# GNN segment-sum: one-hot building per quad of edge tiles, its two hand-off semaphores, and the loading of quad bounds

A Trainium2 kernel in raw Bass, reviewed for correctness before it was run.

## The reference

~~~python
import numpy as np
import jax
import jax.numpy as jnp
def _softmax(x, axis=-1):
    return jax.nn.softmax(x, axis=axis)
def _gelu(x):
    return jax.nn.gelu(x, approximate=True)
def _silu(x):
    return jax.nn.silu(x)
def _sigmoid(x):
    return jax.nn.sigmoid(x)
def _layernorm(x, axis=-1, eps=1e-05):
    m = jnp.mean(x, axis=axis, keepdims=True)
    v = jnp.var(x, axis=axis, keepdims=True)
    return (x - m) / jnp.sqrt(v + eps)
def _scatter_add(tgt, idx, src, axis=0):
    return tgt.at[idx].add(src)
def _segment_sum(src, seg, n):
    return jax.ops.segment_sum(src, seg, n)
kernel_name = 'mk_gps_d1_gnn_r8_efc6e2'
def setup_inputs(seed: int=0):
    np.random.seed(seed)
    _w = jnp.asarray
    def _rec_inputs():
        import jax
        import jax.numpy as jnp
        _gk = jax.random.key(seed)
        x = -0.0003713 + 1 * jax.random.normal(jax.random.fold_in(_gk, 1), (12500, 256), jnp.float32)
        src = jax.random.randint(jax.random.fold_in(_gk, 2), (200000,), 0, 12500, jnp.int32)
        dst = jnp.minimum((12500 * jax.random.uniform(jax.random.fold_in(_gk, 3), (200000,)) ** 2.0).astype(jnp.int32), 99999)
        _o = jnp.argsort(dst, stable=True)
        src = src[_o]
        dst = dst[_o]
        return (x, src, dst)
    x, src, dst = _rec_inputs()
    def _L0_gnn_setup():
        import jax, jax.numpy as jnp
        import numpy as np
        N_NODES = 6250
        N_EDGES = 100000
        D_IN = 256
        D_HID = 256
        LEAKY_SLOPE = 0.01
        def _sage_conv(x, src, dst, Wl, bl, Wr, num_nodes):
            msg = x[src]
            s = jax.ops.segment_sum(msg, dst, num_segments=num_nodes)
            cnt = jax.ops.segment_sum(jnp.ones((msg.shape[0],), x.dtype), dst, num_segments=num_nodes)
            agg = s / jnp.maximum(cnt, 1.0)[:, None]
            return agg @ Wl.T + bl + x @ Wr.T
        key = jax.random.key(seed)
        ks = jax.random.split(key, 12)
        sc = 1.0 / np.sqrt(D_HID)
        inp = {'x': jax.random.normal(ks[0], (N_NODES, D_IN), jnp.float32), 'edge_index': jax.random.randint(ks[1], (2, N_EDGES), 0, N_NODES, jnp.int64)}
        i = 2
        for l in range(3):
            inp[f'Wl{l}'] = jax.random.normal(ks[i], (D_HID, D_HID), jnp.float32) * sc
            i += 1
            inp[f'bl{l}'] = jax.random.normal(ks[i], (D_HID,), jnp.float32) * sc
            i += 1
            inp[f'Wr{l}'] = jax.random.normal(ks[i], (D_HID, D_HID), jnp.float32) * sc
            i += 1
        return inp
    _L0_gnn_all = _L0_gnn_setup()
    _L0_gnn_in = {k: v for k, v in _L0_gnn_all.items() if k in ('Wl0', 'bl0', 'Wr0', 'Wl1', 'bl1', 'Wr1', 'Wl2', 'bl2', 'Wr2')}
    del _L0_gnn_all
    def _L0_mix_setup():
        import jax, jax.numpy as jnp
        import numpy as np
        HEADS = 4
        DIM_HEAD = 32
        key = jax.random.key(seed)
        k1, k2, k3 = jax.random.split(key, 3)
        B, L, D = (16, 1024, 256)
        hidden = HEADS * DIM_HEAD
        x = jax.random.normal(k1, (B, L, D), dtype=jnp.float32)
        W_qkv = jax.random.normal(k2, (D, 3 * hidden), dtype=jnp.float32) * D ** (-0.5)
        W_out = jax.random.normal(k3, (hidden, D), dtype=jnp.float32) * hidden ** (-0.5)
        b_out = jnp.zeros((D,), dtype=jnp.float32)
        return {'x': x, 'W_qkv': W_qkv, 'W_out': W_out, 'b_out': b_out}
    _L0_mix_all = _L0_mix_setup()
    _L0_mix_in = {k: v for k, v in _L0_mix_all.items() if k in ('W_qkv', 'W_out', 'b_out')}
    del _L0_mix_all
    def _L0_ffn_setup():
        import jax, jax.numpy as jnp
        import numpy as np
        NUM_EXPERTS = 8
        TOP_K = 2
        B, S, D = (8, 1024, 256)
        def _moe(tokens, router_w, w1, b1, w2, b2):
            N = tokens.shape[0]
            E = router_w.shape[0]
            logits = tokens.astype(jnp.float32) @ router_w.astype(jnp.float32).T
            probs = jax.nn.softmax(logits, axis=-1)
            rw, re = jax.lax.top_k(probs, TOP_K)
            if TOP_K > 1:
                rw = rw / jnp.maximum(rw.sum(-1, keepdims=True), 1e-12)
            rw = rw.astype(tokens.dtype)
            combine = jnp.zeros((N, E), tokens.dtype).at[jnp.arange(N)[:, None], re].set(rw)
            out = tokens
            for e in range(E):
                h = jax.nn.gelu(tokens @ w1[e] + b1[e], approximate=False)
                y = h @ w2[e] + b2[e]
                out = out + combine[:, e:e + 1] * y
            return out
        key = jax.random.key(seed)
        ks = jax.random.split(key, 4)
        scale = 1.0 / np.sqrt(D).astype(np.float32)
        return {'input_embeddings': jax.random.normal(ks[0], (B, S, D), jnp.float32), 'router_w': jax.random.normal(ks[1], (NUM_EXPERTS, D), jnp.float32) * scale, 'w1': jax.random.normal(ks[2], (NUM_EXPERTS, D, D), jnp.float32) * scale, 'b1': jnp.zeros((NUM_EXPERTS, D), jnp.float32), 'w2': jax.random.normal(ks[3], (NUM_EXPERTS, D, D), jnp.float32) * scale, 'b2': jnp.zeros((NUM_EXPERTS, D), jnp.float32)}
    _L0_ffn_all = _L0_ffn_setup()
    _L0_ffn_in = {k: v for k, v in _L0_ffn_all.items() if k in ('router_w', 'w1', 'b1', 'w2', 'b2')}
    del _L0_ffn_all
    return {'x': x, 'src': src, 'dst': dst, 'L0_gnn_Wl0': _L0_gnn_in['Wl0'], 'L0_gnn_bl0': _L0_gnn_in['bl0'], 'L0_gnn_Wr0': _L0_gnn_in['Wr0'], 'L0_gnn_Wl1': _L0_gnn_in['Wl1'], 'L0_gnn_bl1': _L0_gnn_in['bl1'], 'L0_gnn_Wr1': _L0_gnn_in['Wr1'], 'L0_gnn_Wl2': _L0_gnn_in['Wl2'], 'L0_gnn_bl2': _L0_gnn_in['bl2'], 'L0_gnn_Wr2': _L0_gnn_in['Wr2'], 'L0_mix_W_qkv': _L0_mix_in['W_qkv'], 'L0_mix_W_out': _L0_mix_in['W_out'], 'L0_mix_b_out': _L0_mix_in['b_out'], 'L0_ffn_router_w': _L0_ffn_in['router_w'], 'L0_ffn_w1': _L0_ffn_in['w1'], 'L0_ffn_b1': _L0_ffn_in['b1'], 'L0_ffn_w2': _L0_ffn_in['w2'], 'L0_ffn_b2': _L0_ffn_in['b2']}
def reference(x, src, dst, L0_gnn_Wl0, L0_gnn_bl0, L0_gnn_Wr0, L0_gnn_Wl1, L0_gnn_bl1, L0_gnn_Wr1, L0_gnn_Wl2, L0_gnn_bl2, L0_gnn_Wr2, L0_mix_W_qkv, L0_mix_W_out, L0_mix_b_out, L0_ffn_router_w, L0_ffn_w1, L0_ffn_b1, L0_ffn_w2, L0_ffn_b2):
    import jax
    import jax.numpy as jnp
    def _L0_gnn_ref(x, edge_index, Wl0, bl0, Wr0, Wl1, bl1, Wr1, Wl2, bl2, Wr2):
        import jax, jax.numpy as jnp
        import numpy as np
        N_NODES = 6250
        N_EDGES = 100000
        D_IN = 256
        D_HID = 256
        LEAKY_SLOPE = 0.01
        def _sage_conv(x, src, dst, Wl, bl, Wr, num_nodes):
            msg = x[src]
            s = jax.ops.segment_sum(msg, dst, num_segments=num_nodes)
            cnt = jax.ops.segment_sum(jnp.ones((msg.shape[0],), x.dtype), dst, num_segments=num_nodes)
            agg = s / jnp.maximum(cnt, 1.0)[:, None]
            return agg @ Wl.T + bl + x @ Wr.T
        src, dst = (edge_index[0], edge_index[1])
        n = x.shape[0]
        h = _sage_conv(x, src, dst, Wl0, bl0, Wr0, n)
        h = jax.nn.leaky_relu(h, LEAKY_SLOPE)
        h = _sage_conv(h, src, dst, Wl1, bl1, Wr1, n)
        h = jax.nn.leaky_relu(h, LEAKY_SLOPE)
        h = _sage_conv(h, src, dst, Wl2, bl2, Wr2, n)
        return jax.nn.log_softmax(h, axis=1)
    def _L0_mix_ref(x, W_qkv, W_out, b_out):
        import jax, jax.numpy as jnp
        import numpy as np
        HEADS = 4
        DIM_HEAD = 32
        B, L, D = x.shape
        scale = DIM_HEAD ** (-0.5)
        qkv = jnp.einsum('bld,df->blf', x, W_qkv)
        qkv = qkv.reshape(B, L, 3, HEADS, DIM_HEAD)
        q = jnp.transpose(qkv[:, :, 0], (0, 2, 1, 3)) * scale
        k = jax.nn.softmax(jnp.transpose(qkv[:, :, 1], (0, 2, 1, 3)), axis=2)
        v = jnp.transpose(qkv[:, :, 2], (0, 2, 1, 3))
        context = jnp.einsum('bhld,bhle->bhde', k, v)
        out = jnp.einsum('bhde,bhld->bhle', context, q)
        out = jnp.transpose(out, (0, 2, 1, 3)).reshape(B, L, HEADS * DIM_HEAD)
        return jnp.einsum('blf,fd->bld', out, W_out) + b_out
    def _L0_ffn_ref(input_embeddings, router_w, w1, b1, w2, b2):
        import jax, jax.numpy as jnp
        import numpy as np
        NUM_EXPERTS = 8
        TOP_K = 2
        B, S, D = (8, 1024, 256)
        def _moe(tokens, router_w, w1, b1, w2, b2):
            N = tokens.shape[0]
            E = router_w.shape[0]
            logits = tokens.astype(jnp.float32) @ router_w.astype(jnp.float32).T
            probs = jax.nn.softmax(logits, axis=-1)
            rw, re = jax.lax.top_k(probs, TOP_K)
            if TOP_K > 1:
                rw = rw / jnp.maximum(rw.sum(-1, keepdims=True), 1e-12)
            rw = rw.astype(tokens.dtype)
            combine = jnp.zeros((N, E), tokens.dtype).at[jnp.arange(N)[:, None], re].set(rw)
            out = tokens
            for e in range(E):
                h = jax.nn.gelu(tokens @ w1[e] + b1[e], approximate=False)
                y = h @ w2[e] + b2[e]
                out = out + combine[:, e:e + 1] * y
            return out
        b, s, d = input_embeddings.shape
        tokens = input_embeddings.reshape(b * s, d)
        return _moe(tokens, router_w, w1, b1, w2, b2).reshape(b, s, d)
    edge_index = jnp.stack([src, dst])
    xn = _layernorm(x, axis=-1)
    x = x + _L0_gnn_ref(xn, edge_index, L0_gnn_Wl0, L0_gnn_bl0, L0_gnn_Wr0, L0_gnn_Wl1, L0_gnn_bl1, L0_gnn_Wr1, L0_gnn_Wl2, L0_gnn_bl2, L0_gnn_Wr2) + _L0_mix_ref(xn[None], L0_mix_W_qkv, L0_mix_W_out, L0_mix_b_out)[0]
    x = x + _L0_ffn_ref(_layernorm(x, axis=-1)[None], L0_ffn_router_w, L0_ffn_w1, L0_ffn_b1, L0_ffn_w2, L0_ffn_b2)[0]
    return x
_drawn_inputs = setup_inputs
def setup_inputs(seed=0):
    import zlib
    import numpy as np
    out = dict(_drawn_inputs(seed))
    spreads = {'L0_mix_b_out': (0.0, 0.1), 'L0_ffn_b1': (0.0, 0.8), 'L0_ffn_b2': (0.0, 0.67)}
    factors = {'L0_gnn_bl0': 3.611, 'L0_gnn_bl1': 2.818}
    for name, (base, spread) in spreads.items():
        noise = np.random.default_rng([zlib.crc32(name.encode()), seed]).standard_normal(out[name].shape)
        drawn = base * np.exp(spread * noise) if base else spread * noise
        out[name] = jnp.asarray(drawn.astype(out[name].dtype))
    for name, factor in factors.items():
        out[name] = (out[name] * factor).astype(out[name].dtype)
    return out
~~~

## The kernel before

This version passed the check below.

Parts that the change does not touch are left out, as marked.

~~~python
from contextlib import ExitStack
import concourse.bass as bass
from concourse import mybir
F32 = mybir.dt.float32
F32R = mybir.dt.float32r
I32 = mybir.dt.int32
U32 = mybir.dt.uint32
BF16 = mybir.dt.bfloat16
ALU = mybir.AluOpType
ACT = mybir.ActivationFunctionType
AX = mybir.AxisListType.X
N, E, D = 12500, 200000, 256
P = 128
NB = (N + P - 1) // P
LAST = N - (NB - 1) * P
NP = NB * P
NT = (E + P - 1) // P
NQ = (NT + 3) // 4
NG = (4 * NQ + P - 1) // P
RING = 4
STEPS = NQ + NB - 1
NSB = (NB + 3) // 4
NE = 8
EPS = 1e-5
QSCALE = 32 ** -0.5
NKM = 25
NPAIR = NB // 2
X1_AT, NORM_AT, TURN_AT, ROUTE_AT, COMB_AT, BIAS_AT, MOE_AT, OUT_AT = 5, 7, 8, 10, 11, 12, 11, 16
def pair_at(b, t):
    r = b - t
    u = 2 * (r // 4) + r % 4
    return [u] if r >= 0 and r % 4 < 2 and u < NPAIR else []
def super_at(b, t):
    r = b - t
    return [r // 4] if r >= 0 and r % 4 == 0 and r // 4 < NSB else []
def blocks_of(s):
    return range(4 * s, min(4 * s + 4, NB))
def cols(s):
    return min(512, NP - 512 * s)
def kv_of_slot(b):
    lo, hi = NKM + 1, NB
    if not lo <= b < hi:
        return range(0)
    n = hi - lo
    return range((b - lo) * NB // n, (b - lo + 1) * NB // n)
def gps_kernel(nc, x, src, dst, wl0, bl0, wr0, wl1, bl1, wr1, wl2, bl2, wr2,
               wqkv, wout, bout, rw, w1, b1, w2, b2, out):
    wl, bl, wr = (wl0, wl1, wl2), (bl0, bl1, bl2), (wr0, wr1, wr2)
    with ExitStack() as ctx:
        def sb(name, shape, dt=F32):
            return ctx.enter_context(nc.sbuf_tensor(name, shape, dt))
        def sem(name):
            return ctx.enter_context(nc.semaphore(name))
        def sems(name, n):
            return [sem(f"{name}{i}") for i in range(n)]
        yz = [nc.dram_tensor(f"yz{i}", (2, NP, D), F32, kind="Internal").ap() for i in range(3)]
        yr = nc.dram_tensor("yr", (NP, 2 * D), F32, kind="Internal").ap()
        xmd = nc.dram_tensor("xmd", (NP, D), F32, kind="Internal").ap()
        rwT = sb("rwT", [P, 2, NE])
        rwh = sb("rwh", [P, 2, NE], F32R)
        rwl = sb("rwl", [P, 2, NE], F32R)
        b1T = sb("b1T", [P, 2 * NE])
        b2s = sb("b2s", [NE, D])
        ident = sb("ident", [P, P])
        iot = sb("iot", [P, P])
        thr = sb("thr", [P, 1])
        ones = sb("ones", [1, P])
        zz = sb("zz", [1, 512], BF16)
        idx = sb("idx", [P, NG * P], I32)
        dstT = sb("dstT", [P, NG * P])
        qf = sb("qf", [P, 4])
        qtab = sb("qtab", [P, 1], I32)
        zt = sb("zt", [P, 3, D])
        st6 = sb("st6", [P, 6])
        mv = sb("mv", [P, 2, 2])
        va = sb("va", [P, 2])
        ra = sb("ra", [P, 2])
        rb = sb("rb", [P, 2])
        rs = sb("rs", [P, 4])
        rc = sb("rc", [P, NB])
        cn = sb("cn", [P, 1])
        kmx = sb("kmx", [P, NSB])
        gm = sb("gm", [P, 1])
        neg = sb("neg", [1, P])
        rz = sb("rz", [P, 1])
        nm = sb("nm", [P, 8])
        mx = sb("mx", [P, 8])
        se = sb("se", [P, 8])
        lse = sb("lse", [P, 8])
        cc = sb("cc", [P, 4])
        junk = sb("junk", [P, D])
        lg = sb("lg", [P, 4, NE])
        mx8 = sb("mx8", [P, 4, 8])
        ix8 = sb("ix8", [P, 4, 8], U32)
        ixf = sb("ixf", [P, 4, 2])
        df = sb("df", [P, 4])
        ef = sb("ef", [P, 4])
        wsum = sb("wsum", [P, 4])
        wt = sb("wt", [P, 2, 4])
        c0 = sb("c0", [P, 4, NE])
        c1 = sb("c1", [P, 4, NE])
        comb = sb("comb", [P, 16, NE])
        cT = sb("cT", [NE, 4, P])
        mv3 = sb("mv3", [P, 8, 2])
        va3 = sb("va3", [P, 8])
        ra3 = sb("ra3", [P, 8])
        rb3 = sb("rb3", [P, 8])
        rs3 = sb("rs3", [P, 4, 4])
        with ExitStack() as first:
            def early(name, shape, dt=F32):
                return first.enter_context(nc.sbuf_tensor(name, shape, dt))
            big = early("big", [P, 2 * NP])
            with nc.sbuf_tensor("raw", [P, 2, NG, P], I32) as raw:
                pass
            wlr = early("wlr", [P, 3, 2, 512])
            wqT = early("wqT", [P, D])
            wqs = early("wqs", [P, 2, 384])
            wos = early("wos", [P, D])
            mp = early("mp", [P, 2, D])
            wraw = early("wraw", [P, 2, D])
            ring = early("ring", [P, 4 * RING, 264])
            oh = early("oh", [P, 4 * RING, P])
            xb = early("xb", [P, 4, D])
            hT = early("hT", [P, 2, 2, P])
# ... lines 125 to 137 left out
            yst = early("yst", [P, 4, 512])
            tt = early("tt", [P, 2, D])
        xnT = big[:, :].rearrange("p (k n) -> p k n", k=2)
        rawf = big[:, 2 * NP - 2 * NG * P:2 * NP].rearrange("p (s g n) -> p s g n", s=2, g=NG)
        ring3 = sb("ring3", [P, 4 * RING, 2 * D], F32R)
        oh3 = sb("oh3", [P, 4 * RING, P], F32R)
        w1h = sb("w1h", [P, NE, 2, D], F32R)
        w1l = sb("w1l", [P, NE, 2, D], F32R)
        w2h = sb("w2h", [P, NE, 2, D], F32R)
        w2l = sb("w2l", [P, NE, 2, D], F32R)
        tnh = sb("tnh", [P, 2, 2, 512], F32R)
        tnl = sb("tnl", [P, 2, 2, 512], F32R)
        hgh = sb("hgh", [P, 2, 2, 512], F32R)
        hgl = sb("hgl", [P, 2, 2, 512], F32R)
        gg = sb("gg", [P, 2, 512])
        acc = sb("acc", [P, 16, D])
        tt3 = sb("tt3", [P, 6, D])
        xmt = sb("xmt", [P, 4, D])
        tn3 = sb("tn3", [P, 4, D])
        ps = [ctx.enter_context(nc.psum_tensor(f"ps{i}", [P, 512], F32)) for i in range(8)]
        S = ps[0:2]
        YZ = ps[3:5]
        KV = [ps[5], ps[7]]
        MIX = ps[5]
        CTX = ps[6]
        MS = ps[7]
        SU = [ps[6], ps[7]]
        H = ps[3:5]
        Y = ps[5:7]
        s_raw, s_pad, s_cst = sem("s_raw"), sem("s_pad"), sem("s_cst")
        s_w1 = sems("s_w1", 2)
        s_wr, s_cw = sems("s_wr", 1)[0], sem("s_cw")
        d_cv, p_su, d_su, d_q, p_f0, d_ch = (sem(n) for n in ("d_cv", "p_su", "d_su", "d_q", "p_f0", "d_ch"))
        s_x, s_st, s_z, s_xs, s_xl, s_o, s_yr = (sems(n, k) for n, k in (("s_x", 4), ("s_st", 4), ("s_z", 3), ("s_xs", 2), ("s_xl", 4), ("s_o", 4), ("s_yr", 3)))
        s_g = sems("s_g", RING)
        rel, soh, smm = sem("rel"), sem("soh"), sem("smm")
        p_S, d_ev, d_h, p_T, a_T, p_Y, a_Y, d_Z = (sem(n) for n in ("p_S", "d_ev", "d_h", "p_T", "a_T", "p_Y", "a_Y", "d_Z"))
        p_km, d_km, d_gm, p_gm, a_neg, p_kv, a_ek, a_vx, p_cx = (sem(n) for n in (
            "p_km", "d_km", "d_gm", "p_gm", "a_neg", "p_kv", "a_ek", "a_vx", "p_cx"))
        d_bd, p_f1, a_f1, p_f2, a_f2, p_f3, a_f3, p_mix, d_mix = (sem(n) for n in (
            "d_bd", "p_f1", "a_f1", "p_f2", "a_f2", "p_f3", "a_f3", "p_mix", "d_mix"))
        d_nm, a_se, a_ln, d_x1, d_tn, p_T3, a_T3, p_rt, d_df, a_df, d_cb, p_cb, a_cT, p_b2, d_b2 = (sem(n) for n in (
            "d_nm", "a_se", "a_ln", "d_x1", "d_tn", "p_T3", "a_T3", "p_rt", "d_df", "a_df", "d_cb", "p_cb", "a_cT", "p_b2", "d_b2"))
        d_va, a_r0, a_rs, d_lg = (sem(n) for n in ("d_va", "a_r0", "a_rs", "d_lg"))
        a_yh, d_yl, a_wh, d_wl, d_tl, a_gh, d_gl = (sem(n) for n in ("a_yh", "d_yl", "a_wh", "d_wl", "d_tl", "a_gh", "d_gl"))
        p_H, a_G, p_Yd, d_acc = (sem(n) for n in ("p_H", "a_G", "p_Yd", "d_acc"))
        mats = [(wl[l] if h == 0 else wr[l], l, h) for l in range(3) for h in range(2)]
        jobs = [("i", s, g, min(4, NG - g)) for s in (0, 1) for g in range(0, NG, 4)]
        ntab = len(jobs)
        jobs += [("w", m, 0, 0) for m in range(6)] + [("q", 0, 0, 0), ("r", 0, 0, 0), ("b", 0, 0, 0)]
        def stored(eng, e):
            eng.wait_ge(s_st[e % 4], 16 * (e // 4 + 1))
        def quads(eng, b):
            q0 = eng.value_load(qtab[b:b + 1, 0:1], min_val=0, max_val=NQ - 1)
            q1 = eng.value_load(qtab[b + 1:b + 2, 0:1], min_val=0, max_val=NQ - 1)
            return q0, q1
        def moe(b):
            return [m for m in (2 * (b - MOE_AT), 2 * (b - MOE_AT) + 1) if 0 <= m < NE * NSB]
        SLOTS3 = 4 * (NSB - 1) + OUT_AT + 1
        def TP(e):
            return ps[e % 2] if e < NB else ps[2]
        def f32(ap):
            return ap.bitcast(F32)
        block = ctx.enter_context(nc.Block())
        @block.gpsimd
        def _(eng):
            eng.memset(raw[:, 0, NG - 1, :], 0).then_inc(s_pad, 1)
            eng.memset(raw[:, 1, NG - 1, :], 1000000).then_inc(s_pad, 1)
            eng.memset(ident[:, :], 0.0).then_inc(s_cst, 1)
            eng.wait_ge(s_cst, 1)
            eng.affine_select(out=ident[:, :], in_=ident[:, :], compare_op=ALU.not_equal, fill=1.0, base=0,
                              pattern=[[-1, P]], channel_multiplier=1).then_inc(s_cst, 1)
            eng.iota(iot[:, :], pattern=[[1, P]], base=0, channel_multiplier=0,
                     allow_small_or_imprecise_dtypes=True).then_inc(s_cst, 1)
            eng.iota(thr[:, :], pattern=[[0, 1]], base=0, channel_multiplier=P,
                     allow_small_or_imprecise_dtypes=True).then_inc(s_cst, 1)
            eng.memset(ones[:, :], 1.0).then_inc(s_cst, 1)
            eng.memset(zz[:, :], 0.0).then_inc(s_cst, 1)
            eng.memset(ring[:, :, D:264], 1.0).then_inc(s_cst, 1)
            eng.memset(vx[:, :, P:132], 1.0).then_inc(s_cst, 1)
            eng.memset(bd[:, :], 0.0).then_inc(s_cst, 1)
            eng.wait_ge(d_su, ntab)
            for l in range(3):
                for e in range(NB * l + NB - 4, NB * l + NB):
                    stored(eng, e)
                if l == 2:
                    for e in range(NB - 3, NB):
                        eng.wait_ge(s_yr[e % 3], 16 * (e // 3 + 1))
                for q in range(NQ):
                    eng.wait_ge(rel, l * NQ + max(q - RING + 1, 0))
                    for j in range(4):
                        t, r = 4 * q + j, 4 * (q % RING) + j
                        eng.indirect_dma_start(
                            out=f32(ring3[:, r, :]) if l == 2 else ring[:, r, 0:D],
                            out_offset=None, in_=yr if l == 2 else yz[l][0],
                            in_offset=bass.IndirectOffsetOnAxis(ap=idx[:, t:t + 1], axis=0)).then_inc(s_g[q % RING], 16)
        @block.sync
        def _(eng):
            full = E // P // P
            rest = E // P - full * P
            eng.wait_ge(s_pad, 2)
            for s, a in ((0, src), (1, dst)):
                eng.dma_start(raw[:, s, 0:full, :], a[0:full * P * P].rearrange("(g p n) -> p g n", p=P, n=P)).then_inc(s_raw, 16)
                eng.dma_start(raw[0:rest, s, full, :], a[full * P * P:(E // P) * P].rearrange("(p n) -> p n", n=P)).then_inc(s_raw, 16)
                eng.dma_start(raw[rest:rest + 1, s, full, 0:E % P], a[(E // P) * P:E].rearrange("(a n) -> a n", a=1)).then_inc(s_raw, 16)
            eng.dma_start(wqs[:, :, :], wqkv.rearrange("(k p) n -> p k n", p=P)).then_inc(s_cw, 16)
            eng.dma_start(wos[:, :], wout).then_inc(s_cw, 16)
            eng.dma_start(rwraw[:, :], rw).then_inc(s_cw, 16)
# ... lines 246 to 250 left out
            def load_x(k):
                b = k % NB
                rows = LAST if b == NB - 1 else P
                if 4 <= k and k - 4 < NB:
                    eng.wait_ge(d_h, k - 3)
# ... lines 256 to 264 left out
            def store(e):
# ... lines 266 to 269 left out
                if e < 2 * NB:
                    eng.dma_start(yz[e // NB][:, b * P:b * P + P, :].rearrange("h p n -> p h n"),
                                  yst[:, e % 4, :].rearrange("p (h n) -> p h n", h=2)).then_inc(s_st[e % 4], 16)
                else:
                    eng.dma_start(yz[2][1, b * P:b * P + P, :], yst[:, e % 4, D:2 * D]).then_inc(s_st[e % 4], 16)
                    eng.dma_start(yr[b * P:b * P + P, :], f32(yhl[:, b % 3, :])).then_inc(s_yr[b % 3], 16)
# ... lines 276 to 315 left out
            for k in range(4):
                if k >= 2:
                    eng.wait_ge(d_wl, k - 1)
                w = (w1, w2)[k // 2]
                eng.dma_start(acc[:, 8 * (k % 2):8 * (k % 2) + 8, :].rearrange("p (e k) n -> p e k n", k=2),
                              w[4 * (k % 2):4 * (k % 2) + 4].rearrange("e (k p) n -> p e k n", p=P)).then_inc(s_w1[k % 2], 16)
            for b in range(SLOTS3):
                if b + 2 < NB:
                    load_z(2 * NB + b + 2)
                if 0 <= b - 1 < NB:
                    load_xm(b - 1)
                for s in super_at(b, OUT_AT):
                    eng.wait_ge(d_acc, NE * s + NE)
                    eng.wait_ge(d_b2, min(2 * s + 2, NPAIR))
                    lo, n = 4 * s % 16, cols(s) // P
                    whole = n if s < NSB - 1 else n - 1
                    eng.dma_start(out[512 * s:512 * s + P * whole, :].rearrange("(j p) n -> p j n", p=P),
                                  acc[:, lo:lo + whole, :]).then_inc(s_o[s % 4], 16)
                    if whole < n:
                        eng.dma_start(out[(NB - 1) * P:N, :], acc[0:LAST, lo + whole, :]).then_inc(s_o[(s + 1) % 4], 16)
            for r in range(4):
                n = sum(1 for s in range(NSB + 1) if s % 4 == r)
                eng.wait_ge(s_o[r], 16 * n)
        @block.tensor
        def _(eng):
            eng.wait_ge(s_cst, 9)
            for k, (kind, a, g, n) in enumerate(jobs):
                bank = SU[k % 2]
                if k >= 2:
                    eng.wait_ge(d_su, k - 1)
                if kind == "i":
                    eng.wait_ge(d_cv, a + 1)
                    for j in range(n):
                        mm = eng.transpose(bank[:, j * P:j * P + P], rawf[:, a, g + j, :], ident[:, :])
                elif kind == "w":
                    eng.wait_ge(s_wr, 16 * (a + 1))
                    for kc in range(2):
                        for oc in range(2):
                            mm = eng.transpose(bank[:, kc * 256 + oc * P:kc * 256 + oc * P + P],
                                               wraw[:, oc, kc * P:kc * P + P], ident[:, :])
                elif kind == "q":
                    eng.wait_ge(s_cw, 16 * 9)
                    for kc in range(2):
                        mm = eng.transpose(bank[:, kc * P:kc * P + P], wqs[:, kc, 0:P], ident[:, :])
                elif kind == "r":
                    for kc in range(2):
                        mm = eng.transpose(bank[:, kc * NE:kc * NE + NE], rwraw[:, kc * P:kc * P + P], ident[0:NE, 0:NE])
                else:
                    mm = eng.transpose(bank[:, 0:2 * NE], b1raw[:, :], ident[0:2 * NE, 0:2 * NE])
                mm.then_inc(p_su, 1)
            eng.wait_ge(d_su, len(jobs))
            eng.matmul(SU[0][:, 0:NQ], ones[:, :], dstT[0:1, 0:4 * NQ:4], start=True, stop=True).then_inc(p_f0, 1)
            eng.nop().then_inc(smm, 4 * RING)
            def tr(e):
                eng.wait_ge(d_h, e + 1)
                if e < NB and e >= 2:
                    eng.wait_ge(a_T, e - 1)
                elif e >= NB:
                    eng.wait_ge(a_T, e)
                for kc in range(2):
                    mm = eng.transpose(TP(e)[:, kc * P:kc * P + P], hb[:, e % 3, kc * P:kc * P + P], ident[:, :])
                mm.then_inc(p_T, 1)
            def yzmm(e):
                eng.wait_ge(a_T, e + 1)
                if e >= 2:
                    eng.wait_ge(a_Y, e - 1)
                for kc in range(2):
                    lhsT = xnT[:, kc, e * P:e * P + P] if e < NB else hT[:, e % 2, kc, :]
                    mm = eng.matmul(YZ[e % 2][:, :], lhsT, wlr[:, e // NB, kc, :], start=(kc == 0), stop=(kc == 1))
                mm.then_inc(p_Y, 1)
            def seg(l, b):
                i = NB * l + b
                base = l * STEPS + b
                def quad(q, slot):
                    before = l * len(range(slot, NQ, RING))
                    eng.wait_ge(s_g[slot], q * (64 // RING) + 64 * (before + 1) - slot * (64 // RING))
                    for j in range(4):
                        eng.wait_ge(soh, 4 * q + (4 * base + j + 1))
                        r, h = 4 * slot + j, 4 * ((slot + b) % RING) + j
                        if l < 2:
                            mm = eng.matmul(S[i % 2][:, 0:D + 1], oh[:, h, :], ring[:, r, 0:D + 1],
                                            start=False, stop=False, skip_group_check=True)
                        else:
                            for part in range(2):
                                mm = eng.matmul(S[i % 2][:, 0:D], oh3[:, h, :], ring3[:, r, part * D:part * D + D],
                                                start=False, stop=False, skip_group_check=True)
                        mm.then_inc(smm, 1)
                def by_slot(q, at, lo, n):
                    if n == 1:
                        return quad(q, lo)
                    with eng.If(at < lo + n // 2):
                        by_slot(q, at, lo, n // 2)
                    with eng.Else():
                        by_slot(q, at, lo + n // 2, n // 2)
                q0, q1 = quads(eng, b)
                if i >= 2:
                    eng.wait_ge(d_ev, i - 1)
                else:
                    eng.wait_ge(a_T, NB)
                eng.matmul(S[i % 2][:, 0:D + 1], zz[0:1, 0:P], zz[0:1, 0:D + 1], start=True, stop=False, skip_group_check=True)
                with eng.Fori(q0, q1 + 1) as q:
                    by_slot(q, q % RING, 0, RING)
                    with eng.If(q0 < q):
                        eng.wait_ge(smm, 4 * q + 4 * (base + RING))
                        eng.sem_inc(rel, 1)
                eng.matmul(S[i % 2][:, 0:D + 1], zz[0:1, 0:P], zz[0:1, 0:D + 1], start=False, stop=True,
                           skip_group_check=True).then_inc(p_S, 1)
            def kmax(s):
                n = cols(s)
                if s == 0:
                    eng.wait_ge(a_T, NB)
                if s >= 1:
                    eng.wait_ge(d_km, s)
                for kc in range(2):
                    mm = eng.matmul(KV[0][:, 0:n], wqs[:, kc, P:2 * P], xnT[:, kc, 512 * s:512 * s + n], start=(kc == 0), stop=(kc == 1))
                mm.then_inc(p_km, 1)
            def kv(j):
                eng.wait_ge(a_neg, 1)
                if j >= 2:
                    eng.wait_ge(a_vx, j - 1)
                for kc in range(2):
                    eng.matmul(KV[j % 2][:, 0:256], xnT[:, kc, j * P:j * P + P], wqs[:, kc, P:3 * P], start=(kc == 0), stop=False,
                               skip_group_check=True)
                eng.matmul(KV[j % 2][:, 0:P], ones[:, :], neg[:, :], start=False, stop=True, skip_group_check=True).then_inc(p_kv, 1)
            def context(j):
                n = LAST if j == NB - 1 else P
                eng.wait_ge(a_vx, j + 1)
                eng.matmul(CTX[:, 0:P + 2], ek[0:n, j % 2, :], vx[0:n, j % 2, 0:P + 2], start=(j == 0), stop=(j == NB - 1),
                           skip_group_check=True).then_inc(p_cx, 1)
            def fold_mix():
                eng.wait_ge(d_bd, 1)
                eng.transpose(MS[:, 0:P], bd[:, :], ident[:, :]).then_inc(p_f1, 1)
                eng.wait_ge(a_f1, 1)
                eng.matmul(KV[0][:, 0:D], bdT[:, :], wos[:, :], start=True, stop=True).then_inc(p_f2, 1)
                eng.wait_ge(a_f2, 1)
                for kc in range(2):
                    mm = eng.matmul(MS[:, kc * D:kc * D + D], wqT[:, kc * P:kc * P + P], msb[:, :], start=True, stop=True)
                mm.then_inc(p_f3, 1)
            def mix(b):
                eng.wait_ge(a_f3, 1)
                if b >= 1:
                    eng.wait_ge(d_mix, b)
                for kc in range(2):
                    mm = eng.matmul(MIX[:, 0:D], xnT[:, kc, b * P:b * P + P], mp[:, kc, :], start=(kc == 0), stop=(kc == 1))
                mm.then_inc(p_mix, 1)
            for b in range(NB + 2):
                if b < NB:
                    tr(b)
                if b >= 2:
                    yzmm(b - 2)
            eng.wait_ge(d_q, 1)
            for l in range(2):
                e0 = NB * (l + 1)
                for b in range(NB + 2):
                    if b < NB:
                        seg(l, b)
# ... lines 472 to 501 left out
            def route(s):
                eng.wait_ge(d_tl, min(2 * s + 2, NPAIR))
                if s == 0:
                    eng.wait_ge(a_f3, 1)
                else:
                    eng.wait_ge(d_b2, 2 * s)
                t = s % 2
# ... lines 509 to 574 left out
        def _(eng):
            def turned(e):
# ... lines 577 to 579 left out
                if e == 0:
                    eng.wait_ge(d_su, ntab)
                o = xnT[:, :, e * P:e * P + P] if e < NB else hT[:, e % 2, :, :]
                eng.activation(o, TP(e)[:, 0:256].rearrange("p (k n) -> p k n", k=2), ACT.Copy).then_inc(a_T, 1)
            def keep_y(e):
# ... lines 585 to 682 left out
        def _(eng):
# ... lines 684 to 688 left out
            def stats(a, k):
                c = k % 2
                link(eng.bn_stats(st6[:, :], a))
                link(eng.bn_aggr(mv[:, c, :], st6[:, :]))
                eng.tensor_scalar(va[:, c:c + 1], mv[:, c, 1:2], EPS, None, ALU.add).then_inc(d_va, 1)
            def norm(o, a, k):
                c = k % 2
                eng.wait_ge(a_rs, k + 1)
                eng.wait_ge(d_va, k + 1)
                link(eng.tensor_tensor(rs[:, 0:1], va[:, c:c + 1], rb[:, c:c + 1], ALU.mult))
                link(eng.tensor_tensor(rs[:, 1:2], rs[:, 0:1], rb[:, c:c + 1], ALU.mult))
                link(eng.tensor_scalar(rs[:, 2:3], rs[:, 1:2], -0.5, 1.5, ALU.mult, ALU.add))
                link(eng.tensor_tensor(rs[:, 3:4], rs[:, 2:3], rb[:, c:c + 1], ALU.mult))
                return eng.tensor_scalar(o, a, mv[:, c, 0:1], rs[:, 3:4], ALU.subtract, ALU.mult)
            eng.wait_ge(s_raw, 16 * 6)
            for s in range(2):
                eng.tensor_copy(rawf[:, s, :, :], raw[:, s, :, :]).then_inc(d_cv, 1)
            for k, (kind, a, g, n) in enumerate(jobs):
                bank = SU[k % 2]
                eng.wait_ge(p_su, k + 1)
                if kind == "i":
                    ins = eng.tensor_copy((idx if a == 0 else dstT)[:, g * P:(g + n) * P], bank[:, 0:n * P])
                elif kind == "w":
                    l, h = mats[a][1:]
                    ins = eng.tensor_copy(wlr[:, l, :, h * D:h * D + D], bank[:, :].rearrange("p (k n) -> p k n", k=2))
                elif kind == "q":
                    ins = eng.tensor_copy(wqT[:, :], bank[:, 0:D])
                elif kind == "r":
                    link(eng.tensor_copy(rwT[:, :, :], bank[:, 0:2 * NE].rearrange("p (k n) -> p k n", k=2)))
                    link(eng.tensor_copy(rwh[:, :, :], rwT[:, :, :]))
                    ins = eng.tensor_tensor(rwl[:, :, :], rwT[:, :, :], f32(rwh[:, :, :]), ALU.subtract)
                else:
                    ins = eng.tensor_copy(b1T[:, :], bank[:, 0:2 * NE])
                ins.then_inc(d_su, 1)
            eng.wait_ge(p_f0, 1)
            eng.wait_ge(s_cst, 9)
            eng.wait_ge(d_su, ntab)
            less = rawf[:, 0, :, :].rearrange("p g n -> p (g n)")[:, 0:NQ]
            link(eng.tensor_scalar(less, SU[0][:, 0:NQ], thr[:, 0:1], None, ALU.is_lt))
            link(eng.tensor_reduce(qf[:, 0:1], less, AX, ALU.add))
            link(eng.tensor_scalar(qf[:, 1:2], qf[:, 0:1], -1.0, 0.0, ALU.add, ALU.max))
            link(eng.tensor_copy(qtab[:, :], qf[:, 1:2]))
            eng.nop().then_inc(d_q, 1)
            def z_bias(e):
                eng.wait_ge(a_Y, e + 1)
                if e == 0:
                    eng.wait_ge(s_cw, 16 * 9)
                if e >= 2 * NB:
                    b = e - 2 * NB
                    eng.wait_ge(a_yh, b + 1)
                    eng.tensor_tensor(yhl[:, b % 3, D:2 * D], yst[:, e % 4, 0:D], f32(yhl[:, b % 3, 0:D]), ALU.subtract).then_inc(d_yl, 1)
                eng.tensor_tensor(yst[:, e % 4, D:2 * D], yst[:, e % 4, D:2 * D], blb[:, e // NB, :], ALU.add).then_inc(d_Z, 1)
            def onehots(l, b):
                base = l * STEPS + b
                q0, q1 = quads(eng, b)
                def quad(q):
                    eng.wait_ge(smm, 4 * q + 4 * (base + 1))
                    place = (q + b) % RING
                    for j in range(4):
                        hot = (oh3 if l == 2 else oh)[:, bass.ds(place * 4 + j, 1), :].rearrange("p a n -> p (a n)")
                        eng.tensor_scalar(hot, iot[:, :], float(P * b), dstT[:, bass.ds(q * 4 + j, 1)],
                                          ALU.add, ALU.is_equal).then_inc(soh, 1)
                with eng.Fori(q0, q1 + 1) as q:
                    quad(q)
            def combine(i):
                b = i % NB
                eng.wait_ge(p_S, i + 1)
                if b == NB - 1:
                    eng.sem_inc(rel, 1)
                eng.wait_ge(s_z[i % 3], 16 * (i // 3 + 1))
                if i < NB:
                    link(eng.tensor_scalar(cn[:, :], S[i % 2][:, D:D + 1], 1.0, None, ALU.max))
                    link(eng.reciprocal(rc[:, b:b + 1], cn[:, :]))
                eng.scalar_tensor_tensor(out=(tt3[:, b % 6, :] if i >= 2 * NB else tt[:, i % 2, :]), in0=S[i % 2][:, 0:D], scalar=rc[:, b:b + 1], in1=zt[:, i % 3, :],
                                         op0=ALU.mult, op1=ALU.add).then_inc(d_ev, 1)
                eng.wait_ge(d_ev, i + 1)
            for b in range(NB + 6):
                if b < NB:
                    eng.wait_ge(s_x[b % 4], 16 * (b // 4 + 1))
                    stats(xb[:, b % 4, :], b)
                if 1 <= b <= NB:
                    k = b - 1
                    if k >= 3:
                        eng.wait_ge(p_T, k - 2)
                    norm(hb[:, k % 3, :], xb[:, k % 4, :], k).then_inc(d_h, 1)
                if b >= 6:
                    z_bias(b - 6)
            for l in range(2):
                e0 = NB * (l + 1)
                for b in range(NB + 3):
                    if b < NB:
                        onehots(l, b)
                    if 1 <= b <= NB:
                        i, e = NB * l + b - 1, e0 + b - 1
                        combine(i)
                        eng.wait_ge(p_T, e - 2)
                        eng.scalar_tensor_tensor(out=hb[:, e % 3, :], in0=tt[:, i % 2, :], scalar=0.01, in1=tt[:, i % 2, :],
                                                 op0=ALU.mult, op1=ALU.max).then_inc(d_h, 1)
                    if b >= 3:
                        z_bias(e0 + b - 3)
                    if l == 0:
                        if 1 <= b <= NKM:
                            n = min(512, N - 512 * (b - 1))
                            eng.wait_ge(p_km, b)
                            eng.tensor_reduce(kmx[:, b - 1:b], KV[0][:, 0:n], AX, ALU.max).then_inc(d_km, 1)
                        if b == NKM:
                            eng.wait_ge(d_km, NKM)
                            eng.tensor_reduce(gm[:, :], kmx[:, :], AX, ALU.max).then_inc(d_gm, 1)
                        if b == NB:
                            eng.wait_ge(p_cx, NB)
                            link(eng.reciprocal(rz[:, :], CTX[:, P:P + 1]))
                            for h in range(4):
                                r = slice(32 * h, 32 * h + 32)
                                ins = eng.tensor_scalar(bd[r, r], CTX[r, r], rz[r, 0:1], QSCALE, ALU.mult, ALU.mult)
# ... lines 803 to 805 left out
                    elif 1 <= b <= NB:
                        k = NB + b - 1
                        eng.wait_ge(p_mix, b)
                        eng.wait_ge(s_x[k % 4], 16 * (k // 4 + 1))
                        link(eng.tensor_tensor(mixt[:, :], MIX[:, 0:D], bob[:, :], ALU.add))
                        if b >= 3:
                            eng.wait_ge(s_xs[(b - 1) % 2], 16 * ((b - 1) // 2))
                        eng.tensor_tensor(xmst[:, (b - 1) % 2, :], mixt[:, :], xb[:, k % 4, :], ALU.add).then_inc(d_mix, 1)
            eng.wait_ge(p_mix, NB)
            eng.wait_ge(p_Y, 3 * NB)
# ... lines 816 to 827 left out
            def add_expert(m):
# ... lines 829 to 832 left out
                for j in range(cols(s) // P):
                    a = acc[:, (4 * s + j) % 16, :]
                    ins = eng.scalar_tensor_tensor(out=a, in0=Y[j // 2][:, (j % 2) * D:(j % 2) * D + D],
                                                   scalar=comb[:, (4 * s + j) % 16, e:e + 1], in1=a, op0=ALU.mult, op1=ALU.add)
                ins.then_inc(d_acc, 1)
                eng.wait_ge(d_acc, m + 1)
# ... lines 839 to 844 left out
            def row_max(k):
                link(eng.tensor_reduce(mx[:, k % 8:k % 8 + 1], tt3[:, k % 6, :], AX, ALU.max))
                s = k // 4
                if k == blocks_of(s)[-1]:
                    c = slice(4 * (s % 2), 4 * (s % 2) + cols(s) // P)
                    eng.tensor_scalar(nm[:, c], mx[:, c], -1.0, None, ALU.mult).then_inc(d_nm, 1)
            def first_sum(u):
                s = u // 2
                n = cols(s) // P
                c = slice(4 * (s % 2), 4 * (s % 2) + n)
                if u % 2 == 0:
                    eng.wait_ge(a_ln, s + 1)
                    link(eng.tensor_tensor(cc[:, 0:n], mx[:, c], lse[:, c], ALU.add))
                    if s >= 4:
                        eng.wait_ge(s_o[s % 4], 16 * (s // 4))
                for k in (2 * u, 2 * u + 1):
                    eng.wait_ge(s_xl[k % 4], 16 * (k // 4 + 1))
                    eng.scalar_tensor_tensor(out=acc[:, k % 16, :], in0=tt3[:, k % 6, :], scalar=cc[:, k % 4:k % 4 + 1],
                                             in1=xmt[:, k % 4, :], op0=ALU.subtract, op1=ALU.add).then_inc(d_x1, 1)
                for k in (2 * u, 2 * u + 1):
                    eng.wait_ge(d_x1, k + 1)
                    link(eng.bn_stats(st6[:, :], acc[:, k % 16, :]))
                    link(eng.bn_aggr(mv3[:, k % 8, :], st6[:, :]))
                if 2 * u + 1 == blocks_of(s)[-1]:
                    eng.tensor_scalar(va3[:, c], mv3[:, c, 1:2].rearrange("p n a -> p (n a)"), EPS, None, ALU.add).then_inc(d_va, 1)
            def second_norm(u):
                s = u // 2
                n = cols(s) // P
                c = slice(4 * (s % 2), 4 * (s % 2) + n)
                if u % 2 == 0:
# ... lines 875 to 878 left out
                    link(eng.tensor_tensor(r[1], r[0], rb3[:, c], ALU.mult))
                    link(eng.tensor_scalar(r[2], r[1], -0.5, 1.5, ALU.mult, ALU.add))
                    link(eng.tensor_tensor(r[3], r[2], rb3[:, c], ALU.mult))
                if u >= 2:
# ... lines 883 to 887 left out
                p = slice(2 * u % 16, 2 * u % 16 + 2)
                link(eng.tensor_tensor(acc[:, p, :], acc[:, p, :], tn3[:, 2 * u % 4:2 * u % 4 + 2, :], ALU.add))
            def choose(s):
                n = cols(s) // P
# ... lines 892 to 903 left out
            def weigh(s):
                n = cols(s) // P
                eng.wait_ge(a_df, s + 1)
                link(eng.tensor_scalar(wsum[:, 0:n], ef[:, 0:n], 1.0, None, ALU.add))
                link(eng.reciprocal(wt[:, 0, 0:n], wsum[:, 0:n]))
                link(eng.tensor_tensor(wt[:, 1, 0:n], ef[:, 0:n], wt[:, 0, 0:n], ALU.mult))
                for i, c in enumerate((c0, c1)):
                    for j in range(n):
                        ins = eng.tensor_scalar(c[:, j, :], iot[:, 0:NE], ixf[:, j, i:i + 1], wt[:, i, j:j + 1], ALU.is_equal, ALU.mult)
                link(ins)
                if s >= 4:
                    eng.wait_ge(p_cb, s - 3)
                eng.tensor_tensor(comb[:, 4 * s % 16:4 * s % 16 + n, :], c0[:, 0:n, :], c1[:, 0:n, :], ALU.add).then_inc(d_cb, 1)
                eng.wait_ge(d_cb, s + 1)
            def add_bias2(u):
                eng.wait_ge(p_b2, u + 1)
                p = slice(2 * u % 16, 2 * u % 16 + 2)
                eng.tensor_tensor(acc[:, p, :], MS[:, :].rearrange("p (j n) -> p j n", j=2), acc[:, p, :], ALU.add).then_inc(d_b2, 1)
                eng.wait_ge(d_b2, u + 1)
            for b in range(SLOTS3):
# ... lines 924 to 949 left out
_INS = ['x', 'src', 'dst', 'L0_gnn_Wl0', 'L0_gnn_bl0', 'L0_gnn_Wr0', 'L0_gnn_Wl1', 'L0_gnn_bl1', 'L0_gnn_Wr1',
        'L0_gnn_Wl2', 'L0_gnn_bl2', 'L0_gnn_Wr2', 'L0_mix_W_qkv', 'L0_mix_W_out', 'L0_mix_b_out', 'L0_ffn_router_w',
        'L0_ffn_w1', 'L0_ffn_b1', 'L0_ffn_w2', 'L0_ffn_b2']
_OUTS = [((N, D), 'float32')]
def kernel(**inputs):
# ... lines 955 to 960 left out
    for name in _INS:
        a = _np.ascontiguousarray(inputs[name])
        arrays[f"in_{name}_dram"] = a
        args.append(nc.dram_tensor(f"in_{name}_dram", a.shape, _mybir.dt.from_np(a.dtype), kind="ExternalInput").ap())
    for i, (shape, dtype) in enumerate(_OUTS):
        dt = _mybir.dt.from_np(_np.dtype(dtype))
        args.append(nc.dram_tensor(f"out_{i}_dram", shape, dt, kind="ExternalOutput").ap())
# ... lines 968 to 972 left out
~~~

## The change

The segment-sum loop spends many small Vector instructions building one-hot matrices. This version builds all four one-hots of a quad in a single `tensor_tensor` compare, between a block-shifted iota `iob` and the four destination columns of `dstT`, both broadcast to `[P, 4, P]`. `soh` and `smm` then count quads instead of tiles. Each block's first quad bound reuses the previous block's last bound, so all but the first block of a layer load one register value instead of two.

~~~diff
--- before.py
+++ after.py
@@ -62,8 +62,9 @@
         b1T = sb("b1T", [P, 2 * NE])
         b2s = sb("b2s", [NE, D])
         ident = sb("ident", [P, P])
         iot = sb("iot", [P, P])
+        iob = sb("iob", [P, P])
         thr = sb("thr", [P, 1])
         ones = sb("ones", [1, P])
         zz = sb("zz", [1, 512], BF16)
         idx = sb("idx", [P, NG * P], I32)
@@ -186,11 +187,12 @@
         ntab = len(jobs)
         jobs += [("w", m, 0, 0) for m in range(6)] + [("q", 0, 0, 0), ("r", 0, 0, 0), ("b", 0, 0, 0)]
         def stored(eng, e):
             eng.wait_ge(s_st[e % 4], 16 * (e // 4 + 1))
-        def quads(eng, b):
-            q0 = eng.value_load(qtab[b:b + 1, 0:1], min_val=0, max_val=NQ - 1)
+        def quads(eng, b, last):
+            q0 = last.pop() if b else eng.value_load(qtab[0:1, 0:1], min_val=0, max_val=NQ - 1)
             q1 = eng.value_load(qtab[b + 1:b + 2, 0:1], min_val=0, max_val=NQ - 1)
+            last.append(q1)
             return q0, q1
         def moe(b):
             return [m for m in (2 * (b - MOE_AT), 2 * (b - MOE_AT) + 1) if 0 <= m < NE * NSB]
         SLOTS3 = 4 * (NSB - 1) + OUT_AT + 1
@@ -364,9 +366,9 @@
                     mm = eng.transpose(bank[:, 0:2 * NE], b1raw[:, :], ident[0:2 * NE, 0:2 * NE])
                 mm.then_inc(p_su, 1)
             eng.wait_ge(d_su, len(jobs))
             eng.matmul(SU[0][:, 0:NQ], ones[:, :], dstT[0:1, 0:4 * NQ:4], start=True, stop=True).then_inc(p_f0, 1)
-            eng.nop().then_inc(smm, 4 * RING)
+            eng.nop().then_inc(smm, RING)
             def tr(e):
                 eng.wait_ge(d_h, e + 1)
                 if e < NB and e >= 2:
                     eng.wait_ge(a_T, e - 1)
@@ -382,42 +384,43 @@
                 for kc in range(2):
                     lhsT = xnT[:, kc, e * P:e * P + P] if e < NB else hT[:, e % 2, kc, :]
                     mm = eng.matmul(YZ[e % 2][:, :], lhsT, wlr[:, e // NB, kc, :], start=(kc == 0), stop=(kc == 1))
                 mm.then_inc(p_Y, 1)
+            last = []
             def seg(l, b):
                 i = NB * l + b
                 base = l * STEPS + b
                 def quad(q, slot):
                     before = l * len(range(slot, NQ, RING))
                     eng.wait_ge(s_g[slot], q * (64 // RING) + 64 * (before + 1) - slot * (64 // RING))
+                    eng.wait_ge(soh, q + (base + 1))
                     for j in range(4):
-                        eng.wait_ge(soh, 4 * q + (4 * base + j + 1))
                         r, h = 4 * slot + j, 4 * ((slot + b) % RING) + j
                         if l < 2:
                             mm = eng.matmul(S[i % 2][:, 0:D + 1], oh[:, h, :], ring[:, r, 0:D + 1],
                                             start=False, stop=False, skip_group_check=True)
                         else:
                             for part in range(2):
                                 mm = eng.matmul(S[i % 2][:, 0:D], oh3[:, h, :], ring3[:, r, part * D:part * D + D],
                                                 start=False, stop=False, skip_group_check=True)
-                        mm.then_inc(smm, 1)
+                    mm.then_inc(smm, 1)
                 def by_slot(q, at, lo, n):
                     if n == 1:
                         return quad(q, lo)
                     with eng.If(at < lo + n // 2):
                         by_slot(q, at, lo, n // 2)
                     with eng.Else():
                         by_slot(q, at, lo + n // 2, n // 2)
-                q0, q1 = quads(eng, b)
+                q0, q1 = quads(eng, b, last)
                 if i >= 2:
                     eng.wait_ge(d_ev, i - 1)
                 else:
                     eng.wait_ge(a_T, NB)
                 eng.matmul(S[i % 2][:, 0:D + 1], zz[0:1, 0:P], zz[0:1, 0:D + 1], start=True, stop=False, skip_group_check=True)
                 with eng.Fori(q0, q1 + 1) as q:
                     by_slot(q, q % RING, 0, RING)
                     with eng.If(q0 < q):
-                        eng.wait_ge(smm, 4 * q + 4 * (base + RING))
+                        eng.wait_ge(smm, q + (base + RING))
                         eng.sem_inc(rel, 1)
                 eng.matmul(S[i % 2][:, 0:D + 1], zz[0:1, 0:P], zz[0:1, 0:D + 1], start=False, stop=True,
                            skip_group_check=True).then_inc(p_S, 1)
             def kmax(s):
@@ -737,18 +740,18 @@
                     b = e - 2 * NB
                     eng.wait_ge(a_yh, b + 1)
                     eng.tensor_tensor(yhl[:, b % 3, D:2 * D], yst[:, e % 4, 0:D], f32(yhl[:, b % 3, 0:D]), ALU.subtract).then_inc(d_yl, 1)
                 eng.tensor_tensor(yst[:, e % 4, D:2 * D], yst[:, e % 4, D:2 * D], blb[:, e // NB, :], ALU.add).then_inc(d_Z, 1)
+            last = []
             def onehots(l, b):
                 base = l * STEPS + b
-                q0, q1 = quads(eng, b)
+                q0, q1 = quads(eng, b, last)
                 def quad(q):
-                    eng.wait_ge(smm, 4 * q + 4 * (base + 1))
-                    place = (q + b) % RING
-                    for j in range(4):
-                        hot = (oh3 if l == 2 else oh)[:, bass.ds(place * 4 + j, 1), :].rearrange("p a n -> p (a n)")
-                        eng.tensor_scalar(hot, iot[:, :], float(P * b), dstT[:, bass.ds(q * 4 + j, 1)],
-                                          ALU.add, ALU.is_equal).then_inc(soh, 1)
+                    eng.wait_ge(smm, q + (base + 1))
+                    hot = (oh3 if l == 2 else oh)[:, bass.ds((q + b) % RING * 4, 4), :]
+                    eng.tensor_tensor(hot, iob[:, :].unsqueeze(1).broadcast_to((P, 4, P)),
+                                      dstT[:, bass.ds(q * 4, 4)].unsqueeze(2).broadcast_to((P, 4, P)), ALU.is_equal).then_inc(soh, 1)
+                link(eng.tensor_scalar(iob[:, :], iot[:, :], float(P * b), None, ALU.add))
                 with eng.Fori(q0, q1 + 1) as q:
                     quad(q)
             def combine(i):
                 b = i % NB
~~~

## The check

The check is the build for the chip, then a run in the instruction-level simulator with its race detector on. The run must end, and the outputs must be finite and agree with the reference within bounds. The ways it can end:

A. it passes
B. a data race: two accesses to the same memory (SBUF, PSUM or DRAM) that nothing orders, a PSUM bank conflict among them
C. a semaphore race: a wait that different increments can meet, or an increment or clear that is not ordered with a wait and can change what the wait sees
D. deadlock or hang: instructions wait on each other for ever, whether the build finds the cycle, the simulator stops, or the run times out
E. NaN or inf turns up in an output or on the way
F. wrong values: finite, but they differ from the reference by more than the check allows
G. a read of memory that was never written or still holds another tile's data, or an access out of bounds
H. the build refuses the kernel: no space, an operand or instruction that the hardware rules do not allow, or a check of the builder such as low-precision accumulation
I. the chip stops the program with an error

## The review, before the run

**Semaphore units.** The step index of (q, b) in layer l is `q + base`, with `base = l*STEPS + b`. Neighbouring blocks share their boundary quad. A layer therefore has NQ + NB − 1 = 391 + 98 − 1 = 488 = `STEPS` trips.
- `soh`: one increment per trip. Trip n is the (n+1)-th increment, and PE waits `q + (base + 1)` = n + 1. Exact.
- `smm`: starts at `RING` = 4 and gains one per trip. DVE waits n + 1 before writing, which means trip n − 4 is finished, the last reader of the same four slots. Exact.
- Release: `wait_ge(smm, q + (base + RING))` = 4 + n, so every earlier trip is done before `rel` rises. This is the old wait divided by four.
- The increment sits on the quad's last matmul. The old layer-2 code already relied on a later matmul covering an earlier one (`part` 0 and 1), and matmuls complete in program order.

No new circular wait appears: DVE already needed all four matmuls of trip n − 4. The hidden parts are untouched, so any wait on `smm` or `soh` there would still be in old units. The visible layer-2 entry waits include `p_mix`, `p_Y`, `s_st`, `s_yr` and `rel`.

**Bounds.** Block b's q1 is `qtab[b+1]`, which is block b+1's q0, so the reuse gives the same number. At b = 0 of a new layer the old q1 stays at the bottom of `last`. The next `pop()` takes the newest entry, so this is harmless. Each engine has its own list. The value must outlive one `Fori`. The old PE code already read `q0` inside the loop, so the loop does not overwrite its start value.

**Shapes and indices.** `hot` is `[P,4,P]` at offset `(q + b) % RING * 4`, at most 12 + 4 = 16 slots. PE reads `4 * ((slot + b) % RING) + j`, the same place. `dstT` columns reach 390·4 + 3 = 1563 < 1664. Both inputs start at partition 0. `is_equal` writes 0 or 1, exact in F32R. The iota plus 128·97 stays far below 2^24, so the values match the old form. Writing F32R through `tensor_tensor` already happens for `rwl`.

**`iob`, the least trusted place.** It is a single buffer rewritten per block. The write is wrapped in `link`, so the reads that follow in the loop are ordered after it. The overwrite must follow the previous block's reads.
- For b ≥ 2, `combine(b-2)` lies between them and ends in `eng.wait_ge(d_ev, i + 1)` on a later DVE instruction.
- Between blocks 0 and 1 no combine runs. The only order is DVE program order: the last compare of block 0 reads `iob`, then the `tensor_scalar` writes it.

This is a same-engine write-after-read on a strict FIFO engine. The Trainium skill's VectorE page reports stale same-engine read-after-write; a later instruction's write overtaking an earlier one's reads is a different case, and the FIFO excludes it. A detector that demanded a semaphore even here would report a race, so some weight stays on B.

**Space.** `iob` adds 512 bytes per partition. Persistent tensors come to about 26 KiB. The early set, with sizes inferred for the omitted names, is about 181 KiB. The total is about 207.3 KiB against the roughly 208 KiB usable that the Trainium skill's SBUF page gives. That is tight but appears to fit. The later MoE set is smaller, near 196 KiB.

**Builder.** The remaining risk is `unsqueeze(...).broadcast_to(...)` on a register-offset slice. A zero-step inner dimension on an input is an ordinary access pattern.

Chances: A 71%, B 13%, C 2%, D 3%, E 1%, F 2%, G 1%, H 6%, I 1%.

Forecast: A

## The result

The version failed with a data race.

~~~text
RaceCondition: Single-core race (core 0)
WRITE(iob) without proper synchronization with prior op READ(iob) which is DVE instruction #948, but this WRITE is only synchronized with DVE instructions through #944.
Prior Instruction I-66374 : DVE TensorTensor out=[dt.float32@oh_set:R[DVE_tmp_66389][[2048, 128], [1, 512]]] in=[dt.float32@iob_set:[[128, 128], [0, 4], [1, 128]], dt.float32@dstT_set:R[DVE_tmp_66379][[1664, 128], [1, 4], [0, 128]]] op=AluOpType.is_equal  update:S[soh]++1
Current Instruction I-66404 : DVE TensorScalarPtr out=[dt.float32@iob_set:[[128, 128], [1, 128]]] in=[dt.float32@iot_set:[[128, 128], [1, 128]], 128] op0=AluOpType.add reverse0=False op1=AluOpType.bypass reverse1=False apply_transpose=False is_tensor_scalar_addr=False is_scalar_tensor_tensor=False is_tensor_tensor_scan=False negate_second_output=False  update:S[d_ch]++1
~~~

## The repair

A later version passed the same check. Against the failing version:

~~~diff
--- before.py
+++ after.py
@@ -744,18 +744,20 @@
             last = []
             def onehots(l, b):
                 base = l * STEPS + b
                 q0, q1 = quads(eng, b, last)
                 def quad(q):
                     eng.wait_ge(smm, q + (base + 1))
                     hot = (oh3 if l == 2 else oh)[:, bass.ds((q + b) % RING * 4, 4), :]
                     eng.tensor_tensor(hot, iob[:, :].unsqueeze(1).broadcast_to((P, 4, P)),
                                       dstT[:, bass.ds(q * 4, 4)].unsqueeze(2).broadcast_to((P, 4, P)), ALU.is_equal).then_inc(soh, 1)
+                if base:
+                    eng.wait_ge(soh, q0 + base)
                 link(eng.tensor_scalar(iob[:, :], iot[:, :], float(P * b), None, ALU.add))
                 with eng.Fori(q0, q1 + 1) as q:
                     quad(q)
             def combine(i):
                 b = i % NB
                 eng.wait_ge(p_S, i + 1)
                 if b == NB - 1:
                     eng.sem_inc(rel, 1)
                 eng.wait_ge(s_z[i % 3], 16 * (i // 3 + 1))
~~~

## Why

**The fault.** The change adds one buffer, `iob`, and rewrites it once per block:

`link(eng.tensor_scalar(iob[:, :], iot[:, :], float(P * b), None, ALU.add))`

The compares of the previous block read the same bytes: `eng.tensor_tensor(hot, iob[:, :].unsqueeze(1).broadcast_to((P, 4, P)), ...)`. Before the rewrite for block 1, nothing waits for the last of those reads. The old code read the constant `iot` in place of `iob` and added `float(P * b)` inside each compare, so no such hazard existed.

`link` does not help here. Its update, `S[d_ch]++1` in the message, orders later work after the write. The missing order is with work before it.

**Which trip.** The writer's immediate is 128, which is `P * b` with b = 1. The reader's output is `oh`, so the layer is 0 or 1.

The visible Vector code before the layer loop issues 2 raw copies, 19 job instructions, 4 for the quad table (its `nop` left out), and 98 times 9 for `stats`, `norm` and `z_bias`. That is 907. Layer 0 alone then adds 488 compares, so #948 lies in layer 0.

With block 0's `iob` write as 908, its compares run from 909, and #948 is the fortieth. The input's square-law `dst` puts about 20,239 edges below 128, or about 40 quads of 512 edges. So #948 fits the last compare of block 0, if the tool counts executed Vector instructions in this way.

**Why "only through #944".** Call the step index of a trip n. Before its compare, the trip does `eng.wait_ge(smm, q + (base + 1))`. `smm` starts at 4, so the wait proves that PE finished trip n − 4. PE had waited on `soh` for that trip's compare. The last trip of block 0 therefore leaves Vector synchronised with its own compare of four trips earlier: 948 − 4 = 944.

Between `onehots(0, 0)` and `onehots(0, 1)` the slot loop has nothing else for Vector. `combine` starts at slot 1, after `onehots(0, 1)`, and `z_bias` starts at slot 3. The `iob` write of block 1 is thus issued while the last four compares have no proven completion.

**The repair.** It adds only this:

`if base:` / `eng.wait_ge(soh, q0 + base)`

Block b − 1 ends on quad q0, because neighbouring blocks share their boundary quad. Its last step index is q0 + base − 1, and its increment brings `soh` to q0 + base. `soh` rises only when a compare completes, so every earlier read of `iob` is over before the write. At the start of a layer q0 is 0 and base is a multiple of 488, which is every compare of the layers before.

This is a real order carried by the reader's own semaphore, not a silencing. It adds no cycle, since those compares are already in front of it in Vector's queue. `if base:` skips only the first write, which no compare precedes. Both lines belong to the cure, and no other line changed.

**What stays open.** In the visible loop of layers 0 and 1 for b ≥ 2, and at the start of layers 1 and 2, `combine` already ends in `eng.wait_ge(d_ev, i + 1)` on an instruction issued after those reads. The new wait may be redundant there; a version that guards only block 1 was not run. The repaired version passed with the quad counts, the carried bounds, the broadcast compare and the extra 512 bytes unchanged, so none of these fails the check.

## On a chip

No page or run shown measures a write after a read between two unsynchronised Vector instructions, so harm on the chip is not established. Between Vector instructions, the Trainium skill's page on VectorE measures stale data only for a read after a write, though it also says that an instruction that is not held can start before earlier ones have finished; its PSUM page calls the queue strict FIFO. That makes it plausible, but not shown, that the reads precede the write and only the checker objects.

## The review in hindsight

The review found the exact place. It named `iob` as least trusted, saw that between blocks 0 and 1 "no combine runs", and said a detector that demanded a semaphore would report a race. It then chose A and left B at 13%.

The step that went wrong is "the FIFO excludes it". That argues about what the engine does, while the check includes a race detector, and the review put most of its weight, without support, on the detector accepting issue order on one engine.

The visible code hinted the other way, though mostly for reads after writes. `combine` waits on its own increment with `eng.wait_ge(d_ev, i + 1)`, `add_bias2` with `eng.wait_ge(d_b2, u + 1)`, and chained Vector steps go through `link`.

The review also held the distance of four between the tool's two numbers. It counted that the `smm` wait means "trip n − 4 is finished", but applied this to the one-hot slots and not to `iob`. Applied there, it leaves four reads open at the rewrite.

Its counts for `soh`, `smm` and `rel`, the reuse of the bounds, and the space estimate agree with the repaired version's pass.

## What to carry to other kernels

When a constant operand is replaced by a single buffer that is rewritten per block, look for the wait that proves the last reads finished before the rewrite, even when reader and writer share an engine. The race detector of this check did not accept issue order on Vector as that proof. Here the wait that came back through the ring of four covered the compares only up to the one four trips earlier. Check the first iterations separately, because work that orders later blocks may not have started yet.
